# A change to a kernel

A Trainium2 kernel in Tile for eight cores. Each change is traced through the code before it is run; then its result is given, and at the end why.

## The inputs

From the reference program:

~~~python
kernel_name = 'mk_flamingo_gated_d1_seqx_r2_88a314'
~~~

The reference program's inputs, by name, type and shape, before any split over the cores:

~~~text
x: bfloat16 [4, 2048, 512]
ctx_1024: bfloat16 [4, 128, 512]
g_xattn: bfloat16 [1]
g_ffn: bfloat16 [1]
L0_xattn_Wq: bfloat16 [512, 512]
L0_xattn_bq: bfloat16 [512]
L0_xattn_Wk: bfloat16 [512, 512]
L0_xattn_bk: bfloat16 [512]
L0_xattn_Wv: bfloat16 [512, 512]
L0_xattn_bv: bfloat16 [512]
L0_ffn_Wr: bfloat16 [512, 8]
L0_ffn_br: bfloat16 [8]
L0_ffn_W1: bfloat16 [8, 512, 2048]
L0_ffn_b1: bfloat16 [8, 2048]
L0_ffn_W2: bfloat16 [8, 2048, 512]
L0_ffn_b2: bfloat16 [8, 512]
~~~

## The kernel

This version passes the check below.

~~~python
import contextlib
import concourse.bass as bass
from concourse import mybir
from concourse.libnrt import (
    PhysicalAddress,
    get_dma_mask_from_physical,
    logical_to_physical_core_id,
)
from concourse.masks import make_identity
BF = mybir.dt.bfloat16
F32 = mybir.dt.float32
U32 = mybir.dt.uint32
AF = mybir.ActivationFunctionType
ALU = mybir.AluOpType
AX = mybir.AxisListType
ET = mybir.EngineType
P = 128
D = 512
KT = D // P
F = 2048
FT = F // P
T = 8
CTX = 128
E = 8
EPS = 1e-5
def input_shard_spec():
    return {
        "x": (("core_a", "core_b"), "hbm", None),
        "ctx_1024": (("core_a", "core_b"), None, None),
    }
def rank0_of(arm):
    rank = arm.logical % 8
    dst = logical_to_physical_core_id(arm.logical - rank, arm.node_id_4 & 1, trn_type="TRN2")
    pa = PhysicalAddress.from_phys(dst, node_id=arm.node_id_4)
    mask = get_dma_mask_from_physical(arm.pa.phys, dst)
    return rank, pa, mask
def kernel(tc, ins, outs):
    nc = tc.nc
    x_in = ins["x"][0, :, :].rearrange("(t p) d -> t p d", p=P)
    out_v = outs[0][:, :, :].rearrange("b (h t p) d -> t p (b h) d", h=2, p=P)
    W1 = ins["L0_ffn_W1"]
    W2 = ins["L0_ffn_W2"]
    groups = [list(range(8))]
    with (
        tc.sbuf_pool(name="w", bufs=1) as wp,
        tc.sbuf_pool(name="act", bufs=3) as ap,
        tc.sbuf_pool(name="st", bufs=4) as sp,
        tc.psum_pool(name="ps", bufs=1) as pp,
        contextlib.ExitStack() as es,
    ):
        ctx_sb = wp.tile([P, D], BF, name="ctx_sb")
        wk = wp.tile([P, KT, D], BF, name="wk")
        wq = wp.tile([P, KT, D], BF, name="wq")
        wv = wp.tile([P, KT, D], BF, name="wv")
        xs = [wp.tile([P, D], BF, name=f"x{t}") for t in range(T)]
        w1 = [wp.tile([P, KT, 512], BF, name=f"w1_{c}") for c in range(4)]
        w2 = [wp.tile([P, 4, D], BF, name=f"w2_{c}") for c in range(4)]
        land = [wp.tile([P, 8, D], BF, name=f"land{t}") for t in range(T)]
        peer = wp.tile([1, E], F32, name="peer")
        cc = es.enter_context(
            tc.collective(replica_groups=groups, sems=T + 1, shared_outs=[peer[:]] + [l[:] for l in land])
        )
        nc.sync.dma_start(ctx_sb[:], ins["ctx_1024"][0])
        nc.sync.dma_start(wk[:], ins["L0_xattn_Wk"].rearrange("(k p) h -> p k h", p=P))
        nc.sync.dma_start(wq[:], ins["L0_xattn_Wq"].rearrange("(k p) h -> p k h", p=P))
        for t in range(T):
            nc.scalar.dma_start(xs[t][:], x_in[t])
        nc.sync.dma_start(wv[:], ins["L0_xattn_Wv"].rearrange("(k p) h -> p k h", p=P))
        bq_sb = wp.tile([P, KT], BF, name="bq_sb")
        nc.sync.dma_start(bq_sb[:], ins["L0_xattn_bq"].rearrange("(k p) -> p k", p=P), allow_slow_non_contiguous=True)
        bv_bc = wp.tile([P, D], BF, name="bv_bc")
        nc.sync.dma_start(bv_bc[:], ins["L0_xattn_bv"].rearrange("(o d) -> o d", o=1).broadcast_to([P, D]))
        g_bc = wp.tile([P, 2], BF, name="g_bc")
        nc.sync.dma_start(g_bc[:, 0:1], ins["g_xattn"].rearrange("(o d) -> o d", o=1).broadcast_to([P, 1]))
        nc.sync.dma_start(g_bc[:, 1:2], ins["g_ffn"].rearrange("(o d) -> o d", o=1).broadcast_to([P, 1]))
        b1_raw = wp.tile([P, P], BF, name="b1_raw")
        nc.sync.dma_start(b1_raw[:], ins["L0_ffn_b1"].rearrange("e (t f) -> (e t) f", f=P))
        wr_bf = wp.tile([P, KT, E], BF, name="wr_bf")
        nc.sync.dma_start(wr_bf[:], ins["L0_ffn_Wr"].rearrange("(k p) e -> p k e", p=P))
        br_bf = wp.tile([1, E], BF, name="br_bf")
        nc.sync.dma_start(br_bf[:], ins["L0_ffn_br"].rearrange("(o e) -> o e", o=1))
        ident = wp.tile([P, P], BF, name="ident")
        make_identity(nc, ident[:])
        ones = wp.tile([P, 1], BF, name="ones")
        nc.vector.memset(ones[:], 1.0)
        mhalf = wp.tile([P, 1], F32, name="mhalf")
        nc.vector.memset(mhalf[:], -0.5)
        sel = wp.tile([P, P], BF, name="sel")
        nc.vector.memset(sel[:], 0.0)
        nc.vector.memset(sel[0:1, :], 1.0)
        nc.vector.memset(sel[32:33, :], 1.0)
        tg = wp.tile([P, 2], F32, name="tg")
        nc.scalar.activation(tg[:], g_bc[:], AF.Tanh)
        tgx = wp.tile([P, 1], F32, name="tgx")
        nc.vector.tensor_scalar(tgx[:], tg[:, 0:1], float(1.0 / D**0.5), None, ALU.mult)
        wr = wp.tile([P, KT, E], F32, name="wr")
        nc.vector.tensor_copy(wr[:], wr_bf[:])
        def evict(i, out, in_):
            if i % 2:
                nc.vector.tensor_copy(out, in_)
            else:
                nc.scalar.copy(out, in_)
        ctxT = wp.tile([P, KT, CTX], BF, name="ctxT")
        tp = pp.tile([P, KT, P], BF, name="tp", tag="tp", bufs=2)
        for k in range(KT):
            nc.tensor.transpose(tp[:, k], ctx_sb[:, k * P : (k + 1) * P], ident[:])
        evict(0, ctxT[:], tp[:])
        bqe = wp.tile([P, KT, P], BF, name="bqe")
        nc.gpsimd.memset(bqe[:], 0.0)
        nc.gpsimd.tensor_copy(bqe[:, :, 0:1], bq_sb[:].unsqueeze(2))
        nc.gpsimd.tensor_copy(bqe[:, :, 32:33], bq_sb[:].unsqueeze(2))
        k0t = wp.tile([P, KT, CTX], BF, name="k0t")
        kps = pp.tile([P, KT, CTX], F32, name="kps", tag="mm", bufs=4)
        for h in range(KT):
            for k in range(KT):
                nc.tensor.matmul(kps[:, h], wk[:, k, h * P : (h + 1) * P], ctxT[:, k], start=(k == 0), stop=(k == KT - 1))
        evict(1, k0t[:], kps[:])
        wqT = wp.tile([P, KT, D], BF, name="wqT")
        for h in range(KT):
            tp = pp.tile([P, KT, P], BF, name="tp", tag="tp", bufs=2)
            for k in range(KT):
                nc.tensor.transpose(tp[:, k], wq[:, k, h * P : (h + 1) * P], ident[:])
            evict(h, wqT[:, h], tp[:].rearrange("p k c -> p (k c)"))
        a_sb = wp.tile([P, KT, CTX], BF, name="a_sb")
        aps = pp.tile([P, KT, CTX], F32, name="aps", tag="mm", bufs=4)
        for k in range(KT):
            for h in range(KT):
                nc.tensor.matmul(aps[:, k], wqT[:, h, k * P : (k + 1) * P], k0t[:, h], start=(h == 0), stop=(h == KT - 1))
        evict(0, a_sb[:], aps[:])
        sbp = pp.tile([P, CTX], F32, name="sbp", tag="s", bufs=1)
        for h in range(KT):
            nc.tensor.matmul(sbp[:], bqe[:, h], k0t[:, h], start=(h == 0), stop=(h == KT - 1))
        sb = wp.tile([P, CTX], BF, name="sb")
        nc.vector.tensor_copy(sb[:], sbp[:])
        nc.vector.tensor_tensor(sb[32:64, :], sbp[32:64, :], sb[32:64, :], ALU.subtract)
        v_sb = wp.tile([P, D], BF, name="v_sb")
        vps = pp.tile([P, D], F32, name="vps", tag="mm", bufs=4)
        for k in range(KT):
            nc.tensor.matmul(vps[:], ctxT[:, k], wv[:, k], start=(k == 0), stop=(k == KT - 1))
        vtmp = wp.tile([P, D], F32, name="vtmp")
        nc.vector.tensor_tensor(vtmp[:], vps[:], bv_bc[:], ALU.add)
        nc.vector.tensor_scalar(v_sb[:], vtmp[:], tgx[:], None, ALU.mult)
        b1T = wp.tile([P, E, FT], F32, name="b1T")
        tp = pp.tile([P, KT, P], BF, name="tp", tag="tp", bufs=2)
        nc.tensor.transpose(tp[:, 0], b1_raw[:], ident[:])
        nc.vector.tensor_copy(b1T[:].rearrange("p e t -> p (e t)"), tp[:, 0])
        def layernorm(src, dst):
            st = sp.tile([P, 6], F32, name="st")
            nc.vector.bn_stats(st[:], src)
            mv = sp.tile([P, 2], F32, name="mv")
            nc.vector.bn_aggr(mv[:], st[:])
            ve = sp.tile([P, 1], F32, name="ve")
            nc.vector.tensor_scalar(ve[:], mv[:, 1:2], EPS, None, ALU.add)
            rs = sp.tile([P, 1], F32, name="rs")
            nc.gpsimd.tensor_tensor(rs[:], ve[:], mhalf[:], ALU.pow)
            nc.vector.tensor_scalar(dst, src, mv[:, 0:1], rs[:], ALU.subtract, ALU.mult)
        gps = pp.tile([P, 16], F32, name="gps", tag="g", bufs=1)
        n1T = [wp.tile([P, KT, P], BF, name=f"n1T{t}") for t in range(T)]
        n2T = [wp.tile([P, KT, 512], BF, name=f"n2T{c}") for c in range(2)]
        x1 = [wp.tile([P, D], F32, name=f"x1_{t}") for t in range(T)]
        n2 = [wp.tile([P, D], BF, name=f"n2_{t}") for t in range(T)]
        for t in range(T):
            n1 = ap.tile([P, D], BF, name="n1")
            layernorm(xs[t][:], n1[:])
            tp = pp.tile([P, KT, P], BF, name="tp", tag="tp", bufs=2)
            for k in range(KT):
                nc.tensor.transpose(tp[:, k], n1[:, k * P : (k + 1) * P], ident[:])
            nc.scalar.copy(n1T[t][:], tp[:])
        for t in range(T):
            s = pp.tile([P, CTX], F32, name="s", tag="s", bufs=1)
            for k in range(KT):
                nc.tensor.matmul(s[:], n1T[t][:, k], a_sb[:, k], start=(k == 0), stop=False)
            nc.tensor.matmul(s[:], sel[:], sb[:], start=False, stop=True)
            nm = sp.tile([P, 1], F32, name="nm")
            nc.vector.tensor_reduce(nm[:], s[:], AX.X, ALU.max, negate=True)
            pr = ap.tile([P, CTX], BF, name="pr")
            sm = sp.tile([P, 1], F32, name="sm")
            nc.scalar.activation(pr[:], s[:], AF.Exp, bias=nm[:], accum_out=sm[:])
            rsm = sp.tile([P, 1], F32, name="rsm")
            nc.vector.reciprocal(rsm[:], sm[:])
            tp = pp.tile([P, KT, P], BF, name="tp", tag="tp", bufs=2)
            nc.tensor.transpose(tp[:, 0], pr[:], ident[:])
            pT = ap.tile([P, P], BF, name="pT")
            nc.scalar.copy(pT[:], tp[:, 0])
            o = pp.tile([P, D], F32, name="o", tag="mm", bufs=4)
            nc.tensor.matmul(o[:], pT[:], v_sb[:], start=True, stop=True)
            nc.vector.scalar_tensor_tensor(x1[t][:], o[:], rsm[:], xs[t][:], ALU.mult, ALU.add)
            layernorm(x1[t][:], n2[t][:])
            for k in range(KT):
                nc.tensor.matmul(
                    gps[:, k : k + 1],
                    n2[t][:, k * P : (k + 1) * P],
                    ones[:],
                    start=(t == 0 and k == 0),
                    stop=(t == T - 1 and k == KT - 1),
                    skip_group_check=True,
                )
            tp = pp.tile([P, KT, P], BF, name="tp", tag="tp", bufs=2)
            for k in range(KT):
                nc.tensor.transpose(tp[:, k], n2[t][:, k * P : (k + 1) * P], ident[:])
            evict(t, n2T[t // 4][:, :, (t % 4) * P : (t % 4 + 1) * P], tp[:])
        gsum = wp.tile([P, KT], F32, name="gsum")
        nc.vector.tensor_copy(gsum[:], gps[:, 0:KT])
        lps = pp.tile([P, 16], F32, name="lps", tag="g", bufs=1)
        for k in range(KT):
            nc.tensor.matmul(lps[0:1, 0:E], gsum[:, k : k + 1], wr[:, k], start=(k == 0), stop=(k == KT - 1))
        mine = wp.tile([1, E], F32, name="mine")
        nc.vector.tensor_copy(mine[:], lps[0:1, 0:E])
        got = cc.sems[T]
        for arm in tc.SwitchCoreId([ET.Pool], n=128):
            to = PhysicalAddress(arm.pa.node_id, arm.pa.rid, arm.pa.pnc ^ 1)
            cc.remote_dma(
                peer[:], mine[:], remote_sem=got, pid=to.pnc, routing_id=to.rid, dma_engine_mask=1
            )
        cc.wait_inc(got, 1, acquire=[peer[:]])
        lg = wp.tile([1, E], F32, name="lg")
        nc.vector.tensor_tensor(lg[:], mine[:], peer[:], ALU.add)
        nc.vector.scalar_tensor_tensor(lg[:], lg[:], 1.0 / 2048, br_bf[:], ALU.mult, ALU.add)
        mx = wp.tile([1, 8], F32, name="mx")
        ix = wp.tile([1, 8], U32, name="ix")
        nc.vector.max(mx[:], lg[:])
        nc.vector.max_index(ix[:], mx[:], lg[:])
        e_sp = nc.sync.value_load(ix[0:1, 0:1], min_val=0, max_val=E - 1)
        e_pool = nc.gpsimd.value_load(ix[0:1, 0:1], min_val=0, max_val=E - 1)
        for c in range(4):
            nc.sync.dma_start(
                w1[c][:],
                W1[bass.ds(e_sp, 1), :, c * 512 : (c + 1) * 512].rearrange("o (k p) f -> p (o k) f", p=P),
            )
        for c in range(4):
            nc.sync.dma_start(
                w2[c][:],
                W2[bass.ds(e_sp, 1), c * 512 : (c + 1) * 512, :].rearrange("o (k p) f -> p (o k) f", p=P),
            )
        b2_bc = wp.tile([P, D], BF, name="b2_bc")
        nc.sync.dma_start(b2_bc[:], ins["L0_ffn_b2"][bass.ds(e_sp, 1), :].broadcast_to([P, D]))
        b1 = wp.tile([P, FT], F32, name="b1")
        nc.gpsimd.tensor_copy(b1[:], b1T[:, bass.ds(e_pool, 1), :].rearrange("p o t -> p (o t)"))
        tb2 = wp.tile([P, D], F32, name="tb2")
        nc.gpsimd.tensor_scalar(tb2[:], b2_bc[:], tg[:, 1:2], None, ALU.mult)
        for t in range(T):
            nc.gpsimd.tensor_tensor(x1[t][:], x1[t][:], tb2[:], ALU.add)
        if True:
            for c in range(2):
                hT = [wp.tile([P, 512], BF, name=f"hT{f}") for f in range(FT)]
                for f in range(FT):
                    ps = pp.tile([P, 512], F32, name="h", tag="mm", bufs=4)
                    for k in range(KT):
                        nc.tensor.matmul(
                            ps[:],
                            w1[f // 4][:, k, (f % 4) * P : (f % 4 + 1) * P],
                            n2T[c][:, k],
                            start=(k == 0),
                            stop=(k == KT - 1),
                        )
                    if f % 2:
                        nc.vector.tensor_scalar(hT[f][:], ps[:], b1[:, f : f + 1], 0.0, ALU.add, ALU.max)
                    else:
                        nc.scalar.activation(hT[f][:], ps[:], AF.Relu, bias=b1[:, f : f + 1])
                for tt in range(4):
                    t = c * 4 + tt
                    ps = pp.tile([P, 512], F32, name="y", tag="mm", bufs=4)
                    for f in range(FT):
                        nc.tensor.matmul(
                            ps[:],
                            hT[f][:, tt * P : (tt + 1) * P],
                            w2[f // 4][:, f % 4],
                            start=(f == 0),
                            stop=(f == FT - 1),
                        )
                    ot = wp.tile([P, D], BF, name=f"ot{t}")
                    nc.vector.scalar_tensor_tensor(ot[:], ps[:], tg[:, 1:2], x1[t][:], ALU.mult, ALU.add)
                    recv = cc.sems[t]
                    for arm in tc.SwitchCoreId([ET.Pool, ET.SP], n=256):
                        rank, pa, mask = rank0_of(arm)
                        if rank:
                            cc.remote_dma(
                                land[t][:, rank], ot[:], remote_sem=recv, pid=pa.pnc, routing_id=pa.rid, dma_engine_mask=mask
                            )
                        else:
                            nc.sync.dma_start(out_v[t, :, 0], ot[:])
                            cc.wait_inc(recv, 80, acquire=[land[t][:]])
                            nc.sync.dma_start(out_v[t, :, 1:8], land[t][:, 1:8])
~~~

## The check

Each version is built for the chip and then run in the instruction-level simulator with its race detector on. The run must end, and the outputs must be finite and agree with the reference within bounds. A version can fail by a data race, a semaphore race, a deadlock, NaN or inf, wrong values, a read of memory that it has not written, or a refusal by the build. The simulator fills memory that was never written with NaN and refuses most reads of bytes that still belong to an earlier tile. Tile gives a tile its slot at its first write; tiles of one tag take their slots in the order in which the code first writes them, while other ready work may be reordered; a deadlock over slots is found when the kernel is built.

## Change 1, to the kernel above

~~~diff
--- before.py
+++ after.py
@@ -52,7 +52,7 @@
         wk = wp.tile([P, KT, D], BF, name="wk")
         wq = wp.tile([P, KT, D], BF, name="wq")
         wv = wp.tile([P, KT, D], BF, name="wv")
-        xs = [wp.tile([P, D], BF, name=f"x{t}") for t in range(T)]
+        xs = [wp.tile([P, 4, D], BF, name=f"x{t}") for t in range(2)]
         w1 = [wp.tile([P, KT, 512], BF, name=f"w1_{c}") for c in range(4)]
         w2 = [wp.tile([P, 4, D], BF, name=f"w2_{c}") for c in range(4)]
         land = [wp.tile([P, 8, D], BF, name=f"land{t}") for t in range(T)]
@@ -62,17 +62,17 @@
         )
         nc.sync.dma_start(ctx_sb[:], ins["ctx_1024"][0])
         nc.sync.dma_start(wk[:], ins["L0_xattn_Wk"].rearrange("(k p) h -> p k h", p=P))
+        for j in range(2):
+            nc.scalar.dma_start(xs[j][:], x_in[4 * j : 4 * j + 4].rearrange("t p d -> p t d"))
         nc.sync.dma_start(wq[:], ins["L0_xattn_Wq"].rearrange("(k p) h -> p k h", p=P))
-        for t in range(T):
-            nc.scalar.dma_start(xs[t][:], x_in[t])
         nc.sync.dma_start(wv[:], ins["L0_xattn_Wv"].rearrange("(k p) h -> p k h", p=P))
         bq_sb = wp.tile([P, KT], BF, name="bq_sb")
-        nc.sync.dma_start(bq_sb[:], ins["L0_xattn_bq"].rearrange("(k p) -> p k", p=P), allow_slow_non_contiguous=True)
+        nc.gpsimd.dma_start(bq_sb[:], ins["L0_xattn_bq"].rearrange("(k p) -> p k", p=P), allow_slow_non_contiguous=True)
+        g_bc = wp.tile([P, 2], BF, name="g_bc")
+        nc.gpsimd.dma_start(g_bc[:, 0:1], ins["g_xattn"].rearrange("(o d) -> o d", o=1).broadcast_to([P, 1]))
+        nc.gpsimd.dma_start(g_bc[:, 1:2], ins["g_ffn"].rearrange("(o d) -> o d", o=1).broadcast_to([P, 1]))
         bv_bc = wp.tile([P, D], BF, name="bv_bc")
-        nc.sync.dma_start(bv_bc[:], ins["L0_xattn_bv"].rearrange("(o d) -> o d", o=1).broadcast_to([P, D]))
-        g_bc = wp.tile([P, 2], BF, name="g_bc")
-        nc.sync.dma_start(g_bc[:, 0:1], ins["g_xattn"].rearrange("(o d) -> o d", o=1).broadcast_to([P, 1]))
-        nc.sync.dma_start(g_bc[:, 1:2], ins["g_ffn"].rearrange("(o d) -> o d", o=1).broadcast_to([P, 1]))
+        nc.gpsimd.dma_start(bv_bc[:], ins["L0_xattn_bv"].rearrange("(o d) -> o d", o=1).broadcast_to([P, D]))
         b1_raw = wp.tile([P, P], BF, name="b1_raw")
         nc.sync.dma_start(b1_raw[:], ins["L0_ffn_b1"].rearrange("e (t f) -> (e t) f", f=P))
         wr_bf = wp.tile([P, KT, E], BF, name="wr_bf")
@@ -83,7 +83,7 @@
         make_identity(nc, ident[:])
         ones = wp.tile([P, 1], BF, name="ones")
         nc.vector.memset(ones[:], 1.0)
-        mhalf = wp.tile([P, 1], F32, name="mhalf")
+        mhalf = wp.tile([P, 8], F32, name="mhalf")
         nc.vector.memset(mhalf[:], -0.5)
         sel = wp.tile([P, P], BF, name="sel")
         nc.vector.memset(sel[:], 0.0)
@@ -100,6 +100,11 @@
                 nc.vector.tensor_copy(out, in_)
             else:
                 nc.scalar.copy(out, in_)
+        warm = wp.tile([P, 512], BF, name="warm")
+        nc.vector.memset(warm[:], 0.0)
+        wps = pp.tile([P, 512], F32, name="wps", tag="mm", bufs=4)
+        for i in range(10):
+            nc.tensor.matmul(wps[:], warm[:, 0:P], warm[:], start=True, stop=True)
         ctxT = wp.tile([P, KT, CTX], BF, name="ctxT")
         tp = pp.tile([P, KT, P], BF, name="tp", tag="tp", bufs=2)
         for k in range(KT):
@@ -144,61 +149,85 @@
         tp = pp.tile([P, KT, P], BF, name="tp", tag="tp", bufs=2)
         nc.tensor.transpose(tp[:, 0], b1_raw[:], ident[:])
         nc.vector.tensor_copy(b1T[:].rearrange("p e t -> p (e t)"), tp[:, 0])
-        def layernorm(src, dst):
-            st = sp.tile([P, 6], F32, name="st")
-            nc.vector.bn_stats(st[:], src)
-            mv = sp.tile([P, 2], F32, name="mv")
-            nc.vector.bn_aggr(mv[:], st[:])
-            ve = sp.tile([P, 1], F32, name="ve")
-            nc.vector.tensor_scalar(ve[:], mv[:, 1:2], EPS, None, ALU.add)
-            rs = sp.tile([P, 1], F32, name="rs")
-            nc.gpsimd.tensor_tensor(rs[:], ve[:], mhalf[:], ALU.pow)
-            nc.vector.tensor_scalar(dst, src, mv[:, 0:1], rs[:], ALU.subtract, ALU.mult)
+        def rstd(mv, n):
+            ve = sp.tile([P, n], F32, name="ve")
+            nc.vector.tensor_scalar(ve[:], mv[:, :, 1], EPS, None, ALU.add)
+            rs = sp.tile([P, n], F32, name="rs")
+            nc.gpsimd.tensor_tensor(rs[:], ve[:], mhalf[:, 0:n], ALU.pow)
+            return rs
+        n1T = [wp.tile([P, KT, P], BF, name=f"n1T{t}") for t in range(T)]
+        for g in range(4):
+            mv = sp.tile([P, 2, 2], F32, name="mv")
+            for i in range(2):
+                t = 2 * g + i
+                st = sp.tile([P, 6], F32, name="st")
+                nc.vector.bn_stats(st[:], xs[t // 4][:, t % 4])
+                nc.vector.bn_aggr(mv[:, i], st[:])
+            rs = rstd(mv, 2)
+            for i in range(2):
+                t = 2 * g + i
+                n1 = ap.tile([P, D], BF, name="n1", bufs=4)
+                nc.vector.tensor_scalar(
+                    n1[:], xs[t // 4][:, t % 4], mv[:, i, 0:1], rs[:, i : i + 1], ALU.subtract, ALU.mult
+                )
+                tp = pp.tile([P, KT, P], BF, name="tp", tag="tp", bufs=2)
+                for k in range(KT):
+                    nc.tensor.transpose(tp[:, k], n1[:, k * P : (k + 1) * P], ident[:])
+                nc.scalar.copy(n1T[t][:], tp[:])
         gps = pp.tile([P, 16], F32, name="gps", tag="g", bufs=1)
-        n1T = [wp.tile([P, KT, P], BF, name=f"n1T{t}") for t in range(T)]
         n2T = [wp.tile([P, KT, 512], BF, name=f"n2T{c}") for c in range(2)]
         x1 = [wp.tile([P, D], F32, name=f"x1_{t}") for t in range(T)]
         n2 = [wp.tile([P, D], BF, name=f"n2_{t}") for t in range(T)]
-        for t in range(T):
-            n1 = ap.tile([P, D], BF, name="n1")
-            layernorm(xs[t][:], n1[:])
+        pT = []
+        for g in range(2):
+            s = pp.tile([P, 4, CTX], F32, name="s", tag="s", bufs=1)
+            for i in range(4):
+                t = 4 * g + i
+                for k in range(KT):
+                    nc.tensor.matmul(s[:, i], n1T[t][:, k], a_sb[:, k], start=(k == 0), stop=False)
+                nc.tensor.matmul(s[:, i], sel[:], sb[:], start=False, stop=True)
+            nm = sp.tile([P, 4], F32, name="nm")
+            nc.vector.tensor_reduce(nm[:], s[:], AX.X, ALU.max, negate=True)
+            pr = ap.tile([P, 4, CTX], F32, name="pr", bufs=2)
+            sm = sp.tile([P, 4], F32, name="sm")
+            for i in range(4):
+                nc.scalar.activation(pr[:, i], s[:, i], AF.Exp, bias=nm[:, i : i + 1], accum_out=sm[:, i : i + 1])
+            rsm = sp.tile([P, 4], F32, name="rsm")
+            nc.vector.reciprocal(rsm[:], sm[:])
+            pn = ap.tile([P, 4, CTX], BF, name="pn", bufs=2)
+            nc.vector.tensor_tensor(pn[:], pr[:], rsm[:].unsqueeze(2).broadcast_to([P, 4, CTX]), ALU.mult)
             tp = pp.tile([P, KT, P], BF, name="tp", tag="tp", bufs=2)
-            for k in range(KT):
-                nc.tensor.transpose(tp[:, k], n1[:, k * P : (k + 1) * P], ident[:])
-            nc.scalar.copy(n1T[t][:], tp[:])
-        for t in range(T):
-            s = pp.tile([P, CTX], F32, name="s", tag="s", bufs=1)
-            for k in range(KT):
-                nc.tensor.matmul(s[:], n1T[t][:, k], a_sb[:, k], start=(k == 0), stop=False)
-            nc.tensor.matmul(s[:], sel[:], sb[:], start=False, stop=True)
-            nm = sp.tile([P, 1], F32, name="nm")
-            nc.vector.tensor_reduce(nm[:], s[:], AX.X, ALU.max, negate=True)
-            pr = ap.tile([P, CTX], BF, name="pr")
-            sm = sp.tile([P, 1], F32, name="sm")
-            nc.scalar.activation(pr[:], s[:], AF.Exp, bias=nm[:], accum_out=sm[:])
-            rsm = sp.tile([P, 1], F32, name="rsm")
-            nc.vector.reciprocal(rsm[:], sm[:])
-            tp = pp.tile([P, KT, P], BF, name="tp", tag="tp", bufs=2)
-            nc.tensor.transpose(tp[:, 0], pr[:], ident[:])
-            pT = ap.tile([P, P], BF, name="pT")
-            nc.scalar.copy(pT[:], tp[:, 0])
-            o = pp.tile([P, D], F32, name="o", tag="mm", bufs=4)
-            nc.tensor.matmul(o[:], pT[:], v_sb[:], start=True, stop=True)
-            nc.vector.scalar_tensor_tensor(x1[t][:], o[:], rsm[:], xs[t][:], ALU.mult, ALU.add)
-            layernorm(x1[t][:], n2[t][:])
-            for k in range(KT):
-                nc.tensor.matmul(
-                    gps[:, k : k + 1],
-                    n2[t][:, k * P : (k + 1) * P],
-                    ones[:],
-                    start=(t == 0 and k == 0),
-                    stop=(t == T - 1 and k == KT - 1),
-                    skip_group_check=True,
+            for i in range(4):
+                nc.tensor.transpose(tp[:, i], pn[:, i], ident[:])
+            pTg = ap.tile([P, 4, P], BF, name="pT", bufs=2)
+            nc.vector.tensor_copy(pTg[:], tp[:])
+            pT.append(pTg)
+        for g in range(4):
+            mv = sp.tile([P, 2, 2], F32, name="mv")
+            for i in range(2):
+                t = 2 * g + i
+                o = pp.tile([P, D], F32, name="o", tag="mm", bufs=4)
+                nc.tensor.matmul(o[:], ident[:], xs[t // 4][:, t % 4], start=True, stop=False)
+                nc.tensor.matmul(o[:], pT[t // 4][:, t % 4], v_sb[:], start=False, stop=True)
+                nc.scalar.copy(x1[t][:], o[:])
+                st = sp.tile([P, 6], F32, name="st")
+                nc.vector.bn_stats(st[:], o[:])
+                nc.vector.bn_aggr(mv[:, i], st[:])
+            rs = rstd(mv, 2)
+            for i in range(2):
+                t = 2 * g + i
+                nc.vector.tensor_scalar(
+                    n2[t][:], x1[t][:], mv[:, i, 0:1], rs[:, i : i + 1], ALU.subtract, ALU.mult
                 )
-            tp = pp.tile([P, KT, P], BF, name="tp", tag="tp", bufs=2)
-            for k in range(KT):
-                nc.tensor.transpose(tp[:, k], n2[t][:, k * P : (k + 1) * P], ident[:])
-            evict(t, n2T[t // 4][:, :, (t % 4) * P : (t % 4 + 1) * P], tp[:])
+                for k in range(KT):
+                    nc.tensor.matmul(
+                        gps[:, k : k + 1],
+                        n2[t][:, k * P : (k + 1) * P],
+                        ones[:],
+                        start=(t == 0 and k == 0),
+                        stop=(t == T - 1 and k == KT - 1),
+                        skip_group_check=True,
+                    )
         gsum = wp.tile([P, KT], F32, name="gsum")
         nc.vector.tensor_copy(gsum[:], gps[:, 0:KT])
         lps = pp.tile([P, 16], F32, name="lps", tag="g", bufs=1)
@@ -213,6 +242,11 @@
                 peer[:], mine[:], remote_sem=got, pid=to.pnc, routing_id=to.rid, dma_engine_mask=1
             )
         cc.wait_inc(got, 1, acquire=[peer[:]])
+        for t in range(T):
+            tp = pp.tile([P, KT, P], BF, name="tp", tag="tp", bufs=2)
+            for k in range(KT):
+                nc.tensor.transpose(tp[:, k], n2[t][:, k * P : (k + 1) * P], ident[:])
+            evict(t, n2T[t // 4][:, :, (t % 4) * P : (t % 4 + 1) * P], tp[:])
         lg = wp.tile([1, E], F32, name="lg")
         nc.vector.tensor_tensor(lg[:], mine[:], peer[:], ALU.add)
         nc.vector.scalar_tensor_tensor(lg[:], lg[:], 1.0 / 2048, br_bf[:], ALU.mult, ALU.add)
~~~

### Trace

1. Hunks in order.
- `xs` becomes two tiles `[P, 4, D]` in place of eight `[P, D]`.
- Two scalar-queue loads fill `xs`. The `bq_sb`, `g_bc` and `bv_bc` loads move to gpsimd.
- `mhalf` becomes `[P, 8]`.
- `warm` (`[P, 512]` BF, pool `wp`) is added, with `wps` (tag "mm") and ten matmuls.
- `layernorm` is replaced by `rstd`, with statistics taken in pairs. `n1` gets `bufs=4`.
- Attention runs in two groups of four: `s` `[P, 4, CTX]`, `pr` F32 `bufs=2`, a new `pn`, and `pT` `[P, 4, P]`.
- The residual moves into PSUM through `ident` × `xs`. `x1` is copied by ScalarE.
- The `n2` transposes move after `cc.wait_inc(got, ...)`.

2. `xs` loads. For j=0, `x_in[0:4]` is `[4, 128, 512]`, rearranged to `[128, 4, 512]`, which matches `xs[0]`. For j=1 it is tiles 4 to 7. Readers use `xs[t // 4][:, t % 4]`: t=0 reads `xs[0][:, 0]`, t=5 reads `xs[1][:, 1]`, t=7 reads `xs[1][:, 3]`. Every slice has been written. The partition comes from dim 0, as the Trainium skill's SBUF page requires.

3. Moved small loads. `g_bc` is still declared before `nc.scalar.activation(tg[:], g_bc[:], AF.Tanh)`, and both columns are loaded. `bq_sb` is loaded before `bqe` copies it, and `bv_bc` before `vtmp`. There is no transpose in them, so the gpsimd queue can carry them. Tile orders these reads after the loads.

4. Warm-up. `nc.vector.memset(warm[:], 0.0)` precedes the matmuls, so no NaN is read. `wps` is 512 × 4 = 2048 B, one bank. All ten writes are start/stop groups by one engine in order. No consumer reads `wps`, so its slot is free after the tenth. The mm tag's later tiles are `kps`, `aps`, `vps`, `o`, `h` and `y`, four slots in all.

5. PSUM banks. tp: 4×128×2 = 1024 B padded to a bank, two slots. mm: four. s: 4×128×4 = 2048 B, one slot. g: one. The total is 2+4+1+1 = 8 of 8 banks, so PSUM fits.

6. Does `start=(k == 0)` for `s[:, 1]` destroy `s[:, 0]`? It clears bits over the bank, not data. The i=0 group ended with `nc.tensor.matmul(s[:, i], sel[:], sb[:], start=False, stop=True)` before i=1 begins, and TensorE matmuls run in program order. The finished columns keep their values. The `gps` scheme still has one start (t=0, k=0), and its later columns find clear bits and overwrite.

7. Softmax. `tensor_reduce` of `[P, 4, 128]` over X gives `nm` `[P, 4]`, and each `Exp` uses `nm[:, i : i + 1]`. The four accumulators fill `sm`. `rsm` broadcasts over 128 columns, so `pn` is normalized. Four transposes fill `tp`, and `pTg` `[P, 4, P]` takes them. The list holds two `pT` tiles against `bufs=2`, so both stay live without a slot wait. `s` at g=1 waits only for g=0's reduction and exponentials, which need no later `s`.

8. Residual. `ident`ᵀ × `xs` with `start=True, stop=False`, then `pT`ᵀ × `v_sb` with `stop=True`, gives x + attention in `o`. The old code multiplied by `rsm` at this point; the new code normalized earlier, so the value agrees apart from rounding. ScalarE `copy` and VectorE `bn_stats` both read `o`; Tile serializes two engines on one bank.

9. Pair statistics. `mv` is `[P, 2, 2]`; i=0 and i=1 each write `mv[:, i]`, a `[P, 2]` slice. `mv[:, :, 1]` is the two variances, and `mhalf[:, 0:2]` matches `ve` `[P, 2]`. The Pool `pow` has SBUF operands only. Pointer scalars `mv[:, i, 0:1]` and `rs[:, i : i + 1]` are both F32 `[P, 1]`. Four `n1` slots cover two pairs.

10. Moved transposes. `n2[t]` persists per t, and `n2T` is filled before the FFN matmuls. Does the peer wait depend on them? `mine` comes from `gps`, which needs only `n2` itself, so there is no cycle. The later `x1` + `tb2` write follows the reads of `x1` by dependency.

11. SBUF space, per partition, with small tiles rounded to 32 B. First `wp` in the old version:
- `ctx_sb`, `wk`, `wq`, `wv`: 1024 + 12288 = 13312.
- `xs` 8192, `w1` 16384, `w2` 16384, `land` 65536: running 119808.
- `peer` 32, `bq_sb` 32, `bv_bc` 1024, `g_bc` 32, `b1_raw` 256, `wr_bf` 64, `br_bf` 32: 121280.
- `ident` 256, `ones` 32, `mhalf` 32, `sel` 256, `tg` 32, `tgx` 32, `wr` 128: 122048.
- `ctxT`, `bqe`, `k0t` 3072, `wqT` 4096, `a_sb` 1024, `sb` 256, `v_sb` 1024, `vtmp` 2048, `b1T` 512: 134080.
- `n1T` 8192, `n2T` 8192, `x1` 16384, `n2` 8192: 175040.
- `gsum`, `mine`, `lg`, `mx`, `ix` 160, `b2_bc` 1024, `b1` 64, `tb2` 2048: 178336.
- `hT` 16 × 1024 = 16384, `ot` 8 × 1024 = 8192: 202912.
Old `ap`: (1024 + 256 + 256) × 3 = 4608. Old `sp`: seven tags × 4 × 32 = 896. The old total is 208416 B.

12. The Trainium skill's SBUF page gives 224 KiB active less 16 KiB of descriptor scratch, about 208 KiB = 212992 B. The old version leaves 4576 B, which agrees with its passing.

13. New total. `wp` gains `warm` 1024: 203936. `mhalf` at 8 × 4 = 32 B adds nothing. `ap`: `n1` 4 × 1024 = 4096, `pr` 2 × 4×128×4 = 4096, `pn` 2 × 1024 = 2048, `pT` 2 × 1024 = 2048, in all 12288. `sp` still has seven tags of at most 32 B: 896. The sum is 203936 + 12288 + 896 = 217120 B, which is 4128 B over 212992.

14. Can rounding or sharing remove the excess? Dropping all rounding of small tiles saves far less than 4128 B. The f-string names give distinct tags: `w1`, `land`, `hT` and `x1` must each be live together. All three pools stay open to the end in one `with`, so none returns its space. Nothing printed lets different tags of `wp` share bytes.

15. Weighing. The arithmetic, bank, ordering and operand checks all close. The space sum does not: growth of 8704 B meets 4576 B of room. It would be met when the build places the pools, before any simulated instruction. The remaining doubt is the exact limit, which the page gives as approximate. The forecast is a refusal by the build for lack of SBUF.

Verdict before the run: the build refuses it (chance of passing: 14 in 100).

### Result

The version was refused by the build.

~~~text
ValueError: Not enough space for pool "act" with 12 kb per partition, max_allocated=0 in MemoryType.SB. There was 8.6875 kb per partition left
Pool allocated at kernel.py:61
~~~

## Trying a fix

Step 13 found this fault. The message's 12 kb is its 12288 B for "act"; the 8.6875 kb left is 8896 B, and "st" needs 896 B more, so 4288 B are missing. `n1T` is dead before `hT` is written, so sharing their slots supplies 8192 B and keeps every buffer.

~~~diff
--- before.py
+++ after.py
@@ -156,5 +156,5 @@
             nc.gpsimd.tensor_tensor(rs[:], ve[:], mhalf[:, 0:n], ALU.pow)
             return rs
-        n1T = [wp.tile([P, KT, P], BF, name=f"n1T{t}") for t in range(T)]
+        n1T = [wp.tile([P, KT, P], BF, name=f"n1T{t}", tag=f"hT{t}") for t in range(T)]
         for g in range(4):
             mv = sp.tile([P, 2, 2], F32, name="mv")
@@ -277,5 +277,5 @@
         if True:
             for c in range(2):
-                hT = [wp.tile([P, 512], BF, name=f"hT{f}") for f in range(FT)]
+                hT = [wp.tile([P, 512], BF, name=f"hT{f}", tag=f"hT{f}") for f in range(FT)]
                 for f in range(FT):
                     ps = pp.tile([P, 512], F32, name="h", tag="mm", bufs=4)
~~~

Eight 1024 B slots of `n1T` go to `hT`, so 17088 B stand against 13184 B for "act" and "st", with 3904 B spare. Each `hT` write waits for score matmuls that depend on no `hT`, so no slot cycle arises. What remains is a fault that the refusal hid, such as an operand shape in the grouped softmax; that lowers the odds only somewhat. Chance of passing: 87 in 100.

The patched version passed the check.

The run confirms that the pools now fit and that the check passes; the patched version was not run on a chip. The patch cures the fault and keeps every buffer of the change. It gives up no overlap: each `hT` write already needs the expert choice, hence `gps` over all tiles and every score matmul. `ot` could share the `n1T` slots instead. The tag added on `hT` was not tested alone.

## Why change 1 failed

The rule comes from the message: every pool open at once must fit in one partition together. Within a pool, without `offset=`, tiles of different tags hold separate bytes even when their lives never meet. In the passing kernel the same long-lived `wp` tiles were protected by an `act` of 4608 B and the absence of `warm`. The build refuses the version, so no program exists.

The trace in hindsight. The forecast was right, by the real cause. Step 13 decided it.

Step 12's "leaves 4576 B" is false: taking `act` as placed straight after `wp`, which is likely, the room was 4416 B. Step 13's "4128 B over" then becomes 4288 B, and step 15's "4576 B of room" 4416 B. The missing 160 B belongs to no printed tile. The message does not print the limit itself, and the 212832 B implied here rests on that placement.

Step 14 asked whether sharing could remove the excess and stopped at different tags. The patched version shows that it can: `n1T` and `hT` need not be live together, and one tag for both lets them share, as `tag="mm"` already does in PSUM. The refused version ran nothing, but the patched version keeps the PSUM, ordering and softmax lines of the change, and it passed with them.

To carry over. When a change batches work into larger tiles with more `bufs` in a kernel near the SBUF limit, total bytes times slots for every open pool, and compare the growth with the room the passing version leaves.
